# A change to a kernel

A Trainium2 kernel in raw Bass. Each change is traced through the code before it is run; then its result is given, and at the end why.

## The inputs

The reference program's inputs, by name, type and shape:

~~~text
x: float32 [16, 128, 256]
ctx_2048: float32 [16, 128, 256]
mask_BxS2_ff1: float32 [16, 128]
L0_attn_Wq: float32 [256, 256]
L0_attn_bq: float32 [256]
L0_attn_Bq: float32 [16, 256]
L0_attn_Aq: float32 [256, 16]
L0_attn_Wk: float32 [256, 256]
L0_attn_bk: float32 [256]
L0_attn_Bk: float32 [16, 256]
L0_attn_Ak: float32 [256, 16]
L0_attn_Wv: float32 [256, 256]
L0_attn_bv: float32 [256]
L0_attn_Bv: float32 [16, 256]
L0_attn_Av: float32 [256, 16]
L0_attn_Wo: float32 [256, 256]
L0_attn_bo: float32 [256]
L0_attn_Bo: float32 [16, 256]
L0_attn_Ao: float32 [256, 16]
L0_xattn_ssm_kernel: float32 [16, 256]
L0_xattn_D: float32 [16]
L0_ffn_W: float32 [256, 256]
L0_ffn_gate_w: float32 [8, 256]
L0_ffn_A: float32 [8, 16, 256]
L0_ffn_B: float32 [8, 256, 16]
L1_attn_W_K: float32 [16, 128, 256]
L1_attn_W_Q: float32 [16, 128, 256]
L1_attn_W_V: float32 [16, 128, 256]
L1_attn_W_O: float32 [256, 2048]
L1_xattn_Wq: float32 [256, 256]
L1_xattn_bq: float32 [256]
L1_xattn_Wk: float32 [256, 256]
L1_xattn_bk: float32 [256]
L1_xattn_Wv: float32 [256, 256]
L1_xattn_bv: float32 [256]
L1_xattn_Wqf: float32 [64, 16]
L1_xattn_Wkf: float32 [64, 16]
L1_xattn_Wo: float32 [256, 256]
L1_xattn_bo: float32 [256]
L1_ffn_sim_matrix: float32 [256, 32]
L1_ffn_gates: float32 [32]
L1_ffn_w_q: float32 [32, 64, 256]
L1_ffn_w_k: float32 [32, 64, 256]
L1_ffn_w_v: float32 [32, 64, 256]
L1_ffn_o_weights: float32 [32, 64, 256]
~~~

## The kernel

This version passes the check below. Parts that the changes do not touch are left out, as marked.

~~~python
from contextlib import ExitStack
import concourse.bass as bass
from concourse import mybir
F32 = mybir.dt.float32
F32R = mybir.dt.float32r
ALU = mybir.AluOpType
ACT = mybir.ActivationFunctionType
AX = mybir.AxisListType.X
P = 128
NB = 16
G = 4
NG = NB // G
D = 256
DC = D // P
GT = G * P
# ... lines 16 to 20 left out
        self.eng, self.sem, self.it, self.per, self.n = eng, sem, it, per, 0
# ... lines 22 to 37 left out
    def sem(self, name):
        self.sems.append(self.nc.alloc_semaphore(name=name))
        return self.sems[-1]
# ... lines 41 to 44 left out
class Norm:
    def __init__(self, pr, ctx):
        nc = pr.nc
        self.nc, self.pr = nc, pr
        sb = lambda n, shape, dt: ctx.enter_context(nc.sbuf_tensor(f"norm_{n}", shape, dt))
# ... lines 50 to 53 left out
        self.xT = (sb("xT_hi", [P, DC, GT], F32R), sb("xT_lo", [P, DC, GT], F32R))
        sem = lambda n: nc.alloc_semaphore(name=f"norm_{n}")
# ... lines 56 to 63 left out
        self.base, self.split_base, self.banks = stage * NG, split_stages * NG, banks
# ... lines 65 to 71 left out
    def vector_stats(self, dve, it):
# ... lines 73 to 83 left out
        nc.vector.tensor_scalar(self.rstd[:], self.meanvar[:, :, 1], EPS, None, ALU.add).then_inc(self.s_var, 1)
# ... lines 85 to 92 left out
    def pool_rstd(self, pool, it):
        pool.wait_ge(self.s_var, self.done(it))
        self.nc.gpsimd.tensor_tensor(self.rstd[:], self.rstd[:], self.pr.minus_half[:], ALU.pow)\
            .then_inc(self.s_pool, 1)
# ... lines 97 to 101 left out
    def hi_chunk(self, act, it, c, bank, hi):
        act.wait_ge(self.s_tr, DC * (self.done(it) - 1) + c + 1)
        self.nc.scalar.copy(hi[:, c, :], bank[:, :]).then_inc(self.s_hi, 1)
    def lo_chunk(self, dve, it, c, bank, hi, lo):
        dve.wait_ge(self.s_hi, DC * (self.done(it) - 1) + c + 1)
        self.nc.vector.tensor_tensor(lo[:, c, :], bank[:, :], hi[:, c, :].bitcast(F32), ALU.subtract)\
            .then_inc(self.s_lo, 1)
    def tensor_transpose(self, pe, it):
        pe.wait_ge(self.s_xn, self.done(it))
        for c in range(DC):
            self.turn_chunk(pe, it, c, self.banks[c])
    def scalar_hi(self, act, it, out=None):
        for c in range(DC):
            self.hi_chunk(act, it, c, self.banks[c], self.xT[0] if out is None else out)
    def vector_lo(self, dve, it):
        for c in range(DC):
            self.lo_chunk(dve, it, c, self.banks[c], *self.xT)
def stage_lora_attention(pr):
    nc, io, x, banks = pr.nc, pr.io, pr.x, pr.banks
    H, HD, R = 16, 16, 16
# ... lines 122 to 129 stand in the diff
        norm = pr.norm
        norm.enter_stage(0, 0, b_p)
        w_raw = sb("w_raw", [P, 4, DC, D])
        lora_a = sb("lora_a", [R, 4, D])
        lora_b = sb("lora_b", [R, 4, D])
        w = (sb("w_hi", [P, 4, DC, D], F32R), sb("w_lo", [P, 4, DC, D], F32R))
        qk_bias = sb("qk_bias", [P, 2, DC])
        q_bias = sb("q_bias", [P, 2, DC])
# ... lines 138 to 175 stand in the diff
        def batch_due(n, after):
            return (n - after) // RG if n >= after and (n - after) % RG == 0 and n - after < N else None
        def wait(eng, event, count):
            if count > 0:
                eng.wait_ge(event, count)
# ... lines 181 to 184 left out
        def _(sp):
            sp.dma_start(lora_b[:], io["l0_b"]).then_inc(lora_loaded, 16)
            sp.dma_start(lora_a[:], io["l0_a"]).then_inc(lora_loaded, 16)
            load_x(sp, 0)
            sp.dma_start(w_raw[:], io["l0_w"]).then_inc(loaded, 16)
# ... lines 190 to 192 left out
            sp.dma_start(pr.kt[:], io["ctx_rev"].rearrange("p a b (h c) -> p a (b h) c", c=CONV_C))\
                .then_inc(pr.conv_loaded, 16)
            sp.dma_start(pr.toep[:], io["toeplitz"]).then_inc(pr.conv_loaded, 16)
            sp.dma_start(pr.skip[:], io["conv_d"]).then_inc(pr.conv_loaded, 16)
            sp.dma_start(pr.anti[:], io["anti"]).then_inc(pr.conv_loaded, 16)
# ... lines 198 to 216 stand in the diff
                                        own[:, :, d:CONV_C], ALU.mult)
# ... lines 218 to 239 stand in the diff
                for c in parts:
                    last = product(nc, bank[:, :], pair(w, slice(None), n, c, slice(m * P, m * P + P)),
                                   pair(xT[t % 2], slice(None), c), c == 0, c == DC - 1)
                if c == DC - 1:
                    last.then_inc(done, 1)
            def values(t, half, bank, parts=range(2)):
                for jj in parts:
                    j = 2 * half + jj
                    for c in range(DC):
                        last = product(nc, bank[:, jj * D:(jj + 1) * D],
                                       pair(xT[t % 2], slice(None), c, slice(j * P, j * P + P)),
                                       pair(w, slice(None), 2, c), jj == 0 and c == 0, c == DC - 1)
                if jj == 1:
                    last.then_inc(v_ps, 1)
# ... lines 254 to 301 stand in the diff
                                  c == 0, c == DC - 1)
                ins.then_inc(o_ps, 1)
            def extra(g, u):
                t = g + 1
                if t == NG:
# ... lines 307 to 314 left out
                    pe.wait_ge(norm.s_lo, DC * norm.split(t))
                    q_or_k(t, 0, 0, b_p[0], q_ps)
                elif u == 3:
                    pe.wait_ge(q_ok, DC * t + 1)
# ... lines 319 to 325 stand in the diff
                elif u == 9:
                    pe.wait_ge(k_ok, DC * t + 1)
                    q_or_k(t, 1, 1, b_p[0], k_ps)
                elif u == 10 and t + 1 < NG:
                    pe.wait_ge(k_ok, DC * t + 2)
                    turn_x(t + 1, 0, b_p[0])
                elif u == 11:
                    if t + 1 < NG:
                        pe.wait_ge(norm.s_lo, DC * norm.split(t) + 1)
                    else:
# ... lines 336 to 349 stand in the diff
            for c in range(DC):
# ... lines 351 to 357 stand in the diff
            pe.wait_ge(w_lo, 2)
            for m in range(DC):
                q_or_k(0, m, 0, b_p[m], q_ps)
            pe.wait_ge(w_lo, 3)
            for m in range(DC):
                pe.wait_ge(q_ok, m + 1)
                q_or_k(0, m, 1, b_p[m], k_ps)
# ... lines 365 to 388 stand in the diff
            act.dma_start(pr.ident[:], io["ident"]).then_inc(loaded, 16)
            act.dma_start(v_bias[:], io["l0_v_bias"]).then_inc(loaded, 16)
            act.dma_start(out_bias[:], io["l0_o_bias"]).then_inc(loaded, 16)
            act.dma_start(qk_bias[:], io["l0_qk_bias"]).then_inc(loaded, 16)
            act.dma_start(parity[:], io["parity"]).then_inc(loaded, 16)
# ... lines 394 to 400 stand in the diff
                act.wait_ge(k_ps, DC * t + m + 1)
                nc.scalar.activation(k[:, t % 2, m, :], bank[:, :], ACT.Identity,
                                     bias=qk_bias[:, 1, m:m + 1]).then_inc(k_ok, 1)
            def keep_v(t, half, bank):
                act.wait_ge(v_ps, 2 * t + half + 1)
                wait(act, av_ps, U * (t - 1))
                src = bank[:, :].rearrange("p (j h e d) -> p j h e d", j=2, e=2, d=HD)
                own = v[:, t % 2, 2 * half:2 * half + 2].rearrange("p j (h e) c -> p j h e c", e=2)
                for e in range(2):
# ... lines 410 to 427 stand in the diff
                    keep_v(g, 1, b_p[0])
                if t == NG:
                    return
                if u == 1:
                    norm.hi_chunk(act, t, 1, b_p[0], xT[t % 2][0])
# ... lines 433 to 440 left out
                elif u == 11 and t + 1 < NG:
                    norm.hi_chunk(act, t + 1, 0, b_p[0], xT[(t + 1) % 2][0])
                elif u == 14:
                    keep_v(t, 0, b_p[1])
            for m, n in enumerate((0, 1, 2, 3)):
                act.wait_ge(w_f32, ORDER.index(n) + 1)
                nc.scalar.copy(w[0][:, n], w_raw[:, n]).then_inc(w_hi, 1)
                if m == 1:
                    for c in range(DC):
                        norm.hi_chunk(act, 0, c, b_p[c], xT[0][0])
            act.wait_ge(qb_ok, 1)
            for m in range(DC):
# ... lines 453 to 491 stand in the diff
                nc.vector.tensor_tensor(x[:, b, :], b_p[1][:, 0:D], x[:, b, :], ALU.add).then_inc(x_ok, 1)
            def extra(g, u):
                t = g + 1
                if t + 1 < NG:
                    if u == STATS_AT:
                        dve.wait_ge(pr.x_loaded[t + 1], 16)
                        norm.vector_stats(dve, t + 1)
                    if u == APPLY_AT:
                        norm.vector_apply(dve, t + 1)
                if t == NG:
                    if u == STATS_AT:
                        dve.wait_ge(x_ok, G)
                        norm.vector_stats(dve, NG)
                    if u == APPLY_AT:
                        norm.vector_apply(dve, NG)
                    if u == 0:
                        dve.wait_ge(pr.conv_loaded, 16 * 4)
                    add_skip(pr, (u,))
            dve.wait_ge(pr.x_loaded[0], 16)
            norm.vector_norm(dve, 0)
# ... lines 512 to 518 stand in the diff
            ins.then_inc(qb_ok, 1)
            for n in range(4):
                if n == 1:
                    for c in range(DC):
                        norm.lo_chunk(dve, 0, c, b_p[c], *xT[0])
                dve.wait_ge(w_hi, n + 1)
# ... lines 525 to 544 stand in the diff
                    norm.lo_chunk(dve, g + 2, 0, b_p[0], *xT[g % 2])
# ... lines 546 to 557 stand in the diff
OFF = [d * CONV_C - d * (d - 1) // 2 for d in range(CONV_C)]
GH = G * CONV_H
def conv_input(pr, i):
    return pr.kt[:, :, bass.ds(i * GH, GH), :]
def conv_products(pr, eng, i, distances=range(1, CONV_C)):
    own = conv_input(pr, i)
    for d in distances:
        last = eng.tensor_tensor(pr.kk[:, :, :, OFF[d]:OFF[d] + CONV_C - d], own[:, :, :, 0:CONV_C - d],
                                 own[:, :, :, d:CONV_C], ALU.mult)
    return last
def conv_squares(pr, eng, i):
    own = conv_input(pr, i)
    return eng.tensor_tensor(pr.kk[:, :, :, 0:CONV_C], own, own, ALU.mult)
# ... lines 571 to 574 left out
def stage_long_conv(pr):
    nc, io, x, banks = pr.nc, pr.io, pr.x, pr.banks
    H, C = CONV_H, CONV_C
# ... lines 578 to 580 left out
    N = G * NPAIR
# ... lines 582 to 584 left out
    with ExitStack() as ctx:
        sb = lambda n, shape, dt=F32: ctx.enter_context(nc.sbuf_tensor(f"lc_{n}", shape, dt))
        sem = lambda n: pr.sem(f"lc_{n}")
        norm = pr.norm
        norm.enter_stage(1, 0, b_n)
        xT = sb("xT", [P, DC, GT])
# ... lines 591 to 596 left out
        yq_ok, slot_ps, x_ok = sem("yq_ready"), sem("slot_turned"), sem("x_updated")
# ... lines 598 to 623 left out
        def _(pe):
# ... lines 625 to 640 left out
            def sum_slots(i):
                for s in range(C):
                    pe.wait_ge(yq_ok, i * C + s + 1)
                    for j in range(G):
                        for half in range(HALF):
                            first = (half * G + j) * H
                            last = nc.tensor.matmul(
# ... lines 648 to 650 left out
                                skip_group_check=True)
                    last.then_inc(slot_ps, 1)
            def group(i, first, last):
                if not last:
                    conv(i + 1)
                if not first:
                    pe.wait_ge(x_ok, i * G)
# ... lines 658 to 667 left out
        def _(act):
# ... lines 669 to 689 left out
            nc.scalar.copy(pr.le_w[0], pr.le_w32[:]).then_inc(pr.le_hi, 1)
            nc.scalar.copy(pr.le_u[0][:], pr.le_u32[:]).then_inc(pr.le_hi, 1)
# ... lines 692 to 700 left out
        def _(dve):
            def add_sums(i):
                dve.wait_ge(slot_ps, (i + 1) * C)
                for j in range(G):
                    nc.vector.tensor_tensor(x[:, i * G + j, :], b_x[j // 2][:, (j % 2) * D:(j % 2) * D + D],
                                            x[:, i * G + j, :], ALU.add).then_inc(x_ok, 1)
            def group(i, first, last):
# ... lines 708 to 713 left out
                if last:
                    dve.wait_ge(x_ok, G)
# ... lines 716 to 735 left out
def stage_lora_experts(pr):
    nc, io, x, banks = pr.nc, pr.io, pr.x, pr.banks
    E, R, TOP, ALPHA = 8, 16, 2, 16.0
    W = D + E * R + E
    b_p, b_o, b_h = banks[0:2], banks[2:6], banks[6:8]
    w, up = pr.le_w, pr.le_u
    with ExitStack() as ctx:
        sb = lambda n, shape, dt=F32: ctx.enter_context(nc.sbuf_tensor(f"le_{n}", shape, dt))
        sem = lambda n: pr.sem(f"le_{n}")
        norm = pr.norm
# ... lines 746 to 749 left out
        prob = sb("prob", [P, NB, E])
# ... lines 751 to 759 left out
        d_ok, e_ok, hw_ok = sem("logits_ready"), sem("exps_ready"), sem("hw_ready")
        h_ps, h_hi, h_lo = sem("hT_in_psum"), sem("hT_hi_ready"), sem("hT_ready")
        o_ps, x_ok = sem("out_in_psum"), sem("x_updated")
# ... lines 763 to 767 left out
        PIECES = (0, 3, 6, 9, 11)
        pieces = [(n, at) for n in range(4) for at in range(0, WIDE_COLS, WIDE_CHUNK)]
        @block.sync
        def _(sp):
            for n, (m, at) in enumerate(pieces):
                if n >= RING:
                    sp.wait_ge(wide_lo, n - RING + 1)
                sp.dma_start(raw[n % RING][:], io["wide_w"][m, :, at:at + WIDE_CHUNK]).then_inc(wide_in[n % RING], 16)
        @block.gpsimd
        def _(pool):
            def low_parts(first, last):
                for n in range(first, last):
                    m, at = pieces[n]
                    hi, lo = [t[:, at:at + WIDE_CHUNK] for t in pr.wide[m]]
                    pool.wait_ge(wide_hi, n + 1)
                    nc.gpsimd.tensor_tensor(lo, raw[n % RING][:], hi.bitcast(F32), ALU.subtract).then_inc(wide_lo, 1)
# ... lines 784 to 790 left out
        def _(pe):
# ... lines 792 to 803 left out
            def turn(it):
                pe.wait_ge(hw_ok, it + 1)
                if it >= 2:
                    pe.wait_ge(h_lo, it - 1)
                for j in range(G):
                    last = nc.tensor.transpose(b_h[it % 2][:, j * P:(j + 1) * P], hw[:, j, :], pr.ident[:])
                last.then_inc(h_ps, 1)
            turn(0)
            for it in range(NG):
# ... lines 813 to 817 left out
                for j in range(G):
                    pe.wait_ge(x_ok, it * G + j + 1)
# ... lines 820 to 822 left out
        def _(act):
            def high_parts(first, last):
                for n in range(first, last):
                    m, at = pieces[n]
                    act.wait_ge(wide_in[n % RING], 16 * (n // RING + 1))
                    nc.scalar.copy(pr.wide[m][0][:, at:at + WIDE_CHUNK], raw[n % RING][:]).then_inc(wide_hi, 1)
            for it in range(NG):
# ... lines 830 to 832 left out
                for j in range(G):
                    act.wait_ge(p_ps, it * G + j + 1)
                    nc.scalar.copy(h[:, it * G + j, :], b_o[j][:, D:D + E * R]).then_inc(h_ok, 1)
            act.wait_ge(d_ok, 1)
            nc.scalar.activation(prob[:], logit[:], ACT.Exp).then_inc(e_ok, 1)
            high_parts(PIECES[NG], len(pieces) - 2)
            for it in range(NG):
# ... lines 840 to 844 left out
                nc.scalar.copy(hT[0][:, it % 2], b_h[it % 2][:, :]).then_inc(h_hi, 1)
# ... lines 846 to 848 left out
        def _(dve):
            def keep(it):
                for j in range(G):
                    dve.wait_ge(h_ok, it * G + j + 1)
                    nc.vector.tensor_tensor(x[:, it * G + j, :], b_o[j][:, 0:D], x[:, it * G + j, :], ALU.add)
                    nc.vector.tensor_copy(logit[:, bass.ds(it * G + j, 1), :],
                                          b_o[j][:, D + E * R:W].unsqueeze(1)).then_inc(main_ok, 1)
            dve.sem_inc(main_ok, G)
            dve.sem_inc(x_ok, G)
# ... lines 858 to 866 left out
            nc.vector.tensor_tensor(logit[:], logit[:], per_e(stat[:, 0, :]), ALU.subtract).then_inc(d_ok, 1)
# ... lines 868 to 885 left out
            def weigh(it):
                nc.vector.tensor_tensor(
                    hw[:].rearrange("p j (e r) -> p (j e) r", e=E),
                    h[:, bass.ds(it * G, G), :].rearrange("p j (e r) -> p (j e) r", e=E),
                    rank[:, bass.ds(it * G, G), :].rearrange("p j e -> p (j e)").unsqueeze(2)
                    .to_broadcast([P, G * E, R]), ALU.mult).then_inc(hw_ok, 1)
            def low(it):
                dve.wait_ge(h_hi, it + 1)
                nc.vector.tensor_tensor(hT[1][:, it % 2], b_h[it % 2][:, :], hT[0][:, it % 2].bitcast(F32),
                                        ALU.subtract).then_inc(h_lo, 1)
# ... lines 896 to 918 left out
def stage_wide_attention(pr):
    nc, io, x, banks = pr.nc, pr.io, pr.x, pr.banks
    H, HD = 16, 128
    VH = 4
    SCALE = HD ** -0.5
    b_p, b_s, b_t, b_z, b_o = banks[0:2], banks[2:4], banks[4], banks[5], banks[6:8]
    with ExitStack() as ctx:
        sb = lambda n, shape, dt=F32: ctx.enter_context(nc.sbuf_tensor(f"wa_{n}", shape, dt))
        sem = lambda n: pr.sem(f"wa_{n}")
        norm = pr.norm
        norm.enter_stage(3, 2, b_p)
        xT = norm.xT
# ... lines 931 to 936 left out
        negmax = sb("negmax", [P, 2, G])
        sums = sb("sums", [P, 2, G])
        rsum = sb("rsum", [P, 2, G])
        prob = sb("prob", [P, 2, G, P])
        probT = sb("probT", [P, 2, G, P])
        z = [t[:].rearrange("p (n t) -> p n t", n=2) for t in pr.le_w_or_z]
        loaded = sem("masks_loaded")
        q_ps, q_ok, k_ps, k_ok = sem("q_in_psum"), sem("q_ready"), sem("k_in_psum"), sem("k_ready")
        v_ps, v_ok = sem("v_in_psum"), sem("v_ready")
        s_ps, masked_ok = sem("scores_in_psum"), sem("scores_masked")
        max_ok, exp_ok = sem("negmax_ready"), sem("exps_ready")
        r_ok, prob_ok = sem("rsum_ready"), sem("probs_ready")
        t_ps, t_ok = sem("probsT_in_psum"), sem("probsT_ready")
        z_ps, z_hi, z_lo = sem("z_in_psum"), sem("z_hi_ready"), sem("z_ready")
        o_ps, x_ok = sem("out_in_psum"), sem("x_updated")
# ... lines 952 to 966 left out
        def _(pool):
            def normalise(n, s):
                pool.wait_ge(r_ok, BASE + n + 1)
                nc.gpsimd.tensor_tensor(prob[:, s], prob[:, s], rsum[:, s, :].unsqueeze(2).to_broadcast([P, G, P]),
                                        ALU.mult).then_inc(prob_ok, 1)
# ... lines 972 to 983 left out
        def _(pe):
            def scores(n, s):
                pe.wait_ge(q_ok, BASE + n + 1)
                pe.wait_ge(k_ok, BASE + n + 1)
                pe.wait_ge(masked_ok, BASE + n - 1)
                for j in range(G):
                    t = slice(j * P, (j + 1) * P)
                    last = nc.tensor.matmul(b_s[s][:, t], q[:, s, t], k[:, s, t], start=True, stop=True)
                last.then_inc(s_ps, 1)
# ... lines 993 to 1019 left out
            def turn(n, s):
                pe.wait_ge(prob_ok, BASE + n + 1)
                pe.wait_ge(t_ok, BASE + n)
                for j in range(G):
                    last = nc.tensor.transpose(b_t[:, j * P:(j + 1) * P], prob[:, s, j, :], pr.ident[:])
                last.then_inc(t_ps, 1)
            def weigh(it, h):
                n = it * H + h
                g, m = divmod(h, VH)
                pe.wait_ge(t_ok, BASE + n + 1)
                pe.wait_ge(v_ok, BASE + it * H + G * (g + 1))
                pe.wait_ge(z_lo, BASE + n)
                for j in range(G):
                    last = nc.tensor.matmul(b_z[:, j * P:(j + 1) * P], v[:, g % 2, j, m * HD:(m + 1) * HD],
                                            probT[:, h % 2, j, :], start=True, stop=True)
                last.then_inc(z_ps, 1)
# ... lines 1036 to 1094 left out
        def _(act):
            def exps(n, s):
                act.wait_ge(max_ok, BASE + n + 1)
                for j in range(G):
                    last = nc.scalar.activation(prob[:, s, j, :], prob[:, s, j, :], ACT.Exp,
                                                bias=negmax[:, s, j:j + 1], scale=SCALE,
                                                accum_out=sums[:, s, j:j + 1])
                last.then_inc(exp_ok, 1)
# ... lines 1103 to 1146 left out
        def _(dve):
            def row_max(n, s, chain):
                dve.wait_ge(s_ps, BASE + n + 1)
                dve.wait_ge(t_ps, BASE + n - 1)
                nc.vector.tensor_tensor(prob[:, s], b_s[s][:, :].rearrange("p (j k) -> p j k", j=G),
                                        causal[:].unsqueeze(1).to_broadcast([P, G, P]), ALU.add)\
                    .then_inc(masked_ok, 1)
                dve.wait_ge(masked_ok, BASE + n + 1)
                chain.done(nc.vector.tensor_reduce(negmax[:, s, :], prob[:, s], AX, ALU.max))
                nc.vector.tensor_scalar(negmax[:, s, :], negmax[:, s, :], -SCALE, None, ALU.mult)\
                    .then_inc(max_ok, 1)
# ... lines 1158 to 1161 left out
            def inverse_sums(n, s):
                dve.wait_ge(exp_ok, BASE + n + 1)
                dve.wait_ge(prob_ok, BASE + n - 1)
                nc.vector.reciprocal(rsum[:, s, :], sums[:, s, :]).then_inc(r_ok, 1)
# ... lines 1166 to 1216 left out
        sb = lambda c, n, shape, dt=F32: c.enter_context(nc.sbuf_tensor(n, shape, dt))
        pr.le_w_or_z = (sb(ctx, "le_w_or_z_hi", [P, 2 * GT], F32R), sb(ctx, "le_w_or_z_lo", [P, 2 * GT], F32R))
        pr.le_w = [t[:, 0:DC * W].rearrange("p (c n) -> p c n", c=DC) for t in pr.le_w_or_z]
        pr.le_u = (sb(ctx, "le_u_hi", [P, D], F32R), sb(ctx, "le_u_lo", [P, D], F32R))
        pr.le_order = sb(ctx, "le_order", [P, 8])
# ... lines 1222 to 1234 left out
        pr.wide = [tuple(sb(ctx, f"wide{n}_{part}", [P, WIDE_COLS], F32R) for part in ("hi", "lo"))
                   for n in range(4)]
# ... lines 1237 to 1239 left out
def linear_attention(pr, ctx, mix):
    nc, io, x, banks = pr.nc, pr.io, pr.x, pr.banks
    H, HD, F = 16, 16, 64
    RG = 4
    T = H // 2
    VW = 2 * HD
    b_p, b_v, b_f, b_kv, b_nd = banks[0], banks[1], pr.psum[:, 2:2 + RG, :], banks[6], banks[7]
    sb = lambda n, shape, dt=F32: ctx.enter_context(nc.sbuf_tensor(f"li_{n}", shape, dt))
    both = lambda n, shape: (sb(f"{n}_hi", shape, F32R), sb(f"{n}_lo", shape, F32R))
    sem = lambda n: pr.sem(f"li_{n}")
    norm = pr.norm
# ... lines 1251 to 1256 left out
    v_bias = sb("v_bias", [P, D])
    out_bias = sb("out_bias", [P, D])
# ... lines 1259 to 1271 left out
    oT = both("oT", [P, 2, DC, P])
# ... lines 1273 to 1283 left out
    nd_ps, o_ok = sem("num_den_in_psum"), sem("o_ready")
    den_ok, ot_hi, ot_lo = sem("den_ready"), sem("oT_hi_ready"), sem("oT_ready")
    o_ps, xb_ok, x_ok = sem("out_in_psum"), sem("x_biased"), sem("x_updated")
# ... lines 1287 to 1289 left out
    def wait(eng, event, count):
        if count > 0:
            eng.wait_ge(event, count)
# ... lines 1293 to 1303 left out
    def gpsimd_program(pool):
# ... lines 1305 to 1307 left out
        def add_bias(t):
            pool.wait_ge(norm.s_xn, norm.done(t))
            for j in range(G):
                own = x[:, t * G + j, :]
                ins = nc.gpsimd.tensor_tensor(own, own, out_bias[:], ALU.add)
            ins.then_inc(xb_ok, 1)
# ... lines 1314 to 1324 left out
    def tensor_program(pe):
# ... lines 1326 to 1345 left out
        def query_features(t, m):
# ... lines 1347 to 1349 left out
            for r in range(RG):
                rows = slice(32 * r, 32 * r + 32)
                last = nc.tensor.matmul(b_f[:, r, :], wf[rows, 0, :], qT[rows, m, :], start=True, stop=True)
            last.then_inc(qf_ps, 1)
        def key_features(n):
# ... lines 1355 to 1358 left out
            for m in range(DC):
                for r in range(RG):
                    rows = slice(32 * r, 32 * r + 32)
# ... lines 1362 to 1373 left out
        def numerators_and_denominators(n):
# ... lines 1375 to 1378 left out
            for part in range(2):
                for m in range(DC):
                    for r in range(RG):
                        at = (part * DC + m) * P
# ... lines 1383 to 1578 left out
        def divide(n, chain):
            dve.wait_ge(den_ok, n + 1)
            chain.done(nc.vector.reciprocal(rden[:], den[:]))
            wait(dve, ot_hi, n)
            nc.vector.tensor_tensor(o[:].rearrange("p c t -> p (c t)"), b_nd[:, 0:D], rden[:], ALU.mult)\
                .then_inc(o_ok, 1)
# ... lines 1585 to 1662 left out
class ExpertMix:
    E, H, K = 32, 64, 16
    RG = P // E
    LOW = -3e38
    def __init__(self, pr, ctx):
        nc = pr.nc
        self.nc, self.pr = nc, pr
        E, H, RG = self.E, self.H, self.RG
        sb = lambda n, shape, dt=F32: ctx.enter_context(nc.sbuf_tensor(f"em_{n}", shape, dt))
        sem = lambda n: pr.sem(f"em_{n}")
        self.w = sb("w", [P, 2, 4096])
        self.xT = sb("xT", [P, DC, NB, P])
# ... lines 1675 to 1687 left out
        self.ones = sb("ones", [P, NB])
# ... lines 1689 to 1706 left out
        self.exp_in, self.exp_ok = sem("exp_in"), sem("exp_ready")
        self.r_ok, self.rT_ps, self.rT_ok = sem("routing_ready"), sem("routingT_in_psum"), sem("routingT_ready")
        self.v_ps, self.o_ps = sem("mix_v_in_psum"), sem("mix_o_in_psum")
        self.v_ok = [sem("mix_v_kept_act"), sem("mix_v_kept_vec")]
        self.o_ok = [sem("mix_o_kept_act"), sem("mix_o_kept_vec")]
        self.h_ps, self.h_ok = sem("hT_in_psum"), [sem("hT_kept_act"), sem("hT_kept_vec")]
        self.out_ps, self.x_ok, self.stored = sem("out_in_psum"), sem("x_updated"), sem("stored")
# ... lines 1714 to 1717 left out
        half = NB * P
# ... lines 1719 to 1738 left out
        half = self.pr.minus_half
# ... lines 1740 to 1781 left out
        c, half = divmod(n, 2)
        own = self.pr.banks[n].rearrange("p (h g b) -> p h g b", h=8, g=self.RG)
# ... lines 1784 to 1796 left out
    def tensor_program(self, pe):
        nc, pr, banks = self.nc, self.pr, self.pr.banks
        E, H = self.E, self.H
        ident, norm, xT, rep = pr.ident, pr.norm, self.xT, self.rep
# ... lines 1801 to 1873 left out
        norm = self.pr.norm
# ... lines 1875 to 1880 left out
        nc, banks = self.nc, self.pr.banks
# ... lines 1882 to 1903 left out
    def vector_program(self, dve):
        nc, x, banks = self.nc, self.pr.x, self.pr.banks
        E, RG = self.E, self.RG
# ... lines 1907 to 2001 left out
def build(nc, io, stages):
    pr = Program(nc, io)
    with ExitStack() as ctx:
        pr.x = ctx.enter_context(nc.sbuf_tensor("x", [P, NB, D], F32))
        pr.ident = ctx.enter_context(nc.sbuf_tensor("ident", [P, P], F32))
        pr.wait_slot = ctx.enter_context(nc.sbuf_tensor("wait_slot", [1, 1], F32))
        pr.minus_half = ctx.enter_context(nc.sbuf_tensor("minus_half", [P, G], F32))
        pr.psum = ctx.enter_context(nc.psum_tensor("bank", [P, 8, 512], F32))
        pr.banks = [pr.psum[:, n, :] for n in range(8)]
        pr.norm = Norm(pr, ctx)
        pr.h_or_w = ctx.enter_context(nc.sbuf_tensor("h_or_w", [P, 2 * DC * D + 2 * 512], F32))
        pr.x_loaded = [pr.sem(f"x_loaded{t}") for t in range(NG)]
        pr.const_ok = pr.sem("consts_ready")
        pr.conv_loaded = nc.alloc_semaphore(name="conv_consts_loaded")
        pr.le_loaded = nc.alloc_semaphore(name="le_weights_loaded")
        pr.le_hi = nc.alloc_semaphore(name="le_weights_hi")
        pr.w_loaded = nc.alloc_semaphore(name="li_w_loaded")
# ... lines 2019 to 2025 left out
def kernel(**inputs):
# ... lines 2027 to 2039 left out
    rows = (16 * np.array(heads)[:, None] + np.arange(16)).reshape(-1)
# ... lines 2041 to 2080 left out
    for name, v in r.items():
        v = np.ascontiguousarray(v)
        arrays[f"in_{name}"] = v
        io[name] = nc.dram_tensor(f"in_{name}", v.shape, mybir.dt.from_np(v.dtype), kind="ExternalInput").ap()
    io["out"] = nc.dram_tensor("out_x", (NB, P, D), F32, kind="ExternalOutput").ap()
# ... lines 2086 to 2088 left out
~~~

## The check

Each version is built for the chip and then run in the instruction-level simulator with its race detector on. The run must end, and the outputs must be finite and agree with the reference within bounds. A version can fail by a data race, a semaphore race, a deadlock, NaN or inf, wrong values, a read of memory that it has not written, or a refusal by the build. The simulator fills memory that was never written with NaN and refuses most reads of bytes that still belong to an earlier tile. The race detector takes semaphore waits and drains, with what follows from them, as order. Queue order serves between TensorE's matmuls and transposes, except in the row-tile case below; on another engine it does not order a compute instruction's write after an earlier compute instruction's read, whatever the distance. It also counts as data races, when nothing orders them, two engines on one PSUM bank and 32-partition quadrant, reads included; two matmuls from different row tiles of one tiling mode into one bank and quadrant; and two Pool instructions in which different Q7 cores both read or both write the same 16 partitions, the cores being counted from each operand's start partition. A wait on an engine's compute instruction covers its earlier compute instructions. Most reads of SBUF or PSUM bytes last written under another tensor's name are refused, padding included.

## Change 1, to the kernel above

~~~diff
--- before.py
+++ after.py
@@ -122,8 +122,10 @@
     RG = 4
     U = G * RG
     N = NG * U
+    NPH = N // 2
     LORA = 0.5
-    b_p, b_s, b_t, b_v = banks[0:2], banks[2:6], banks[6], banks[7]
+    b_p, b_s, b_e, b_v = banks[0:2], banks[2:4], banks[4:6], banks[6:8]
+    b_w = banks[2:6]
     with ExitStack() as ctx:
         sb = lambda n, shape, dt=F32: ctx.enter_context(nc.sbuf_tensor(f"la_{n}", shape, dt))
         sem = lambda n: pr.sem(f"la_{n}")
@@ -138,38 +140,41 @@
         v_bias = sb("v_bias", [P, DC])
         out_bias = sb("out_bias", [P, D])
         parity = sb("parity", [P, 2])
-        q = sb("q", [P, 2, 2, DC, GT])
+        ident_r = sb("ident_r", [P, P], F32R)
+        ones = sb("ones", [P, 2, 2 * HD])
+        q = sb("q", [P, 2, DC, 2, GT])
         k = sb("k", [P, 2, DC, GT])
         VW = 2 * HD
         at = 2 * GH * NPAIR
         v = pr.shared[:, at:at + 2 * G * H * VW].rearrange("p (i j h c) -> p i j h c", i=2, j=G, h=H)
-        NP, NS = 3, 4
-        negmax = sb("negmax", [P, NS, 4])
-        sums = sb("sums", [P, NS, 4])
-        rsum = sb("rsum", [P, NS, 4])
+        NP, NS = 4, 4
+        negmax = sb("negmax", [P, NS, 4], F32R)
         at += 2 * G * H * VW
-        prob, probT = [pr.shared[:, at + 4 * P * n:at + 4 * P * (n + m)].rearrange("p (i s k) -> p i s k", i=m, s=4)
-                       for n, m in ((0, NP), (NP, 2))]
+        probT = pr.shared[:, at:at + 4 * P * NP].rearrange("p (i s k) -> p i s k", i=NP, s=4)
+        rsum = sb("rsum", [P, P])
+        o = sb("o", [P, 2, DC, P])
         oT = (sb("oT_hi", [P, 2, DC, P], F32R), sb("oT_lo", [P, 2, DC, P], F32R))
         xT = [norm.xT, (sb("xT_hi", [P, DC, GT], F32R), sb("xT_lo", [P, DC, GT], F32R))]
         loaded = sem("weights_loaded")
         w_ps, w_f32, w_hi, w_lo = sem("w_in_psum"), sem("w_f32"), sem("w_hi"), sem("w_ready")
         bias_ps, bias_ok, xb_ok = sem("bias_in_psum"), sem("bias_ready"), sem("x_biased")
-        qb_ok = sem("q_bias_ready")
+        qb_ok, ident_ok = sem("q_bias_ready"), sem("ident_r_ready")
         q_ps, q_ok = sem("q_in_psum"), sem("q_ready")
         k_ps, k_ok = sem("k_in_psum"), sem("k_ready")
         v_ps, v_ok = sem("v_in_psum"), sem("v_ready")
-        s_ps, max_ok, exp_ok = sem("scores_in_psum"), sem("negmax_ready"), sem("exps_ready")
-        r_ok, prob_ok = sem("rsum_ready"), sem("probs_ready")
-        t_ps, t_ok = sem("probsT_in_psum"), sem("probsT_ready")
-        av_ps, ot_hi, ot_lo = sem("oT_in_psum"), sem("oT_hi_ready"), sem("oT_ready")
+        s_ps, max_ok = sem("scores_in_psum"), sem("negmax_ready")
+        e_ps, exp_ok = sem("shifted_scoresT_in_psum"), sem("expsT_ready")
+        av_ps, sum_ok = sem("oT_in_psum"), sem("rsum_ready")
+        o_ok, ot_hi, ot_lo = sem("oT_divided"), sem("oT_hi_ready"), sem("oT_ready")
         o_ps, x_ok = sem("out_in_psum"), sem("x_updated")
         v_zero = sem("v_cleared")
         lora_loaded = sem("lora_loaded")
         NLOAD = 6
         block = ctx.enter_context(nc.Block())
-        STATS_AT, APPLY_AT, BIAS_AT = 3, 6, 10
-        HI_AT, PROJECT_AT, ADD_AT = RG + 1, RG + 3, RG + 4
+        STATS_AT, APPLY_AT = 3, 7
+        WEIGH_AT = 4
+        DIVIDE_AT = 6
+        HI_AT, PROJECT_AT, ADD_AT = RG + 5, RG + 7, RG + 8
         ORDER = (2, 0, 1, 3)
         def head(r, s):
             return (r // 2) * 8 + 2 * s + r % 2
@@ -198,19 +203,17 @@
         @block.gpsimd
         def _(pool):
             nc.gpsimd.memset(pr.minus_half[:], -0.5).then_inc(pr.const_ok, 1)
+            nc.gpsimd.memset(ones[:], 0.0).then_inc(v_zero, 1)
             nc.gpsimd.memset(v[:], 0.0).then_inc(v_zero, 1)
+            pool.wait_ge(v_zero, 1)
+            for e in range(2):
+                nc.gpsimd.memset(ones[:, e, e * HD:(e + 1) * HD], 1.0).then_inc(v_zero, 1)
             pool.wait_ge(pr.const_ok, 1)
-            def add_bias(t, j):
+            def add_bias(t):
                 pool.wait_ge(norm.s_xn, norm.done(t))
-                own = x[:, t * G + j, :]
-                nc.gpsimd.tensor_tensor(own, own, out_bias[:], ALU.add).then_inc(xb_ok, 1)
-            def normalise(n):
-                pool.wait_ge(r_ok, n + 1)
-                own = prob[:, n % NP]
-                nc.gpsimd.tensor_tensor(own, own, rsum[:, n % NS, :].unsqueeze(2).to_broadcast([P, 4, P]), ALU.mult)\
-                    .then_inc(prob_ok, 1)
-            PIECES = [(d, half) for d in range(CONV_C) for half in range(2)]
-            FIRST = N - U - len(PIECES)
+                for j in range(G):
+                    own = x[:, t * G + j, :]
+                    nc.gpsimd.tensor_tensor(own, own, out_bias[:], ALU.add).then_inc(xb_ok, 1)
             def conv_piece(d, half):
                 own = conv_input(pr, 0)[:, half]
                 nc.gpsimd.tensor_tensor(pr.kk[:, half, :, OFF[d]:OFF[d] + CONV_C - d], own[:, :, 0:CONV_C - d],
@@ -218,22 +221,17 @@
             norm.pool_rstd(pool, 0)
             norm.pool_rstd(pool, 1)
             pool.wait_ge(bias_ok, 1)
-            for j in range(G):
-                add_bias(0, j)
-            normalise(0)
-            for n in range(N - 1):
-                g, u = divmod(n, U)
-                normalise(n + 1)
-                if g + 2 < NG and u == STATS_AT:
-                    norm.pool_rstd(pool, g + 2)
-                if g + 1 < NG and BIAS_AT <= u < BIAS_AT + G:
-                    add_bias(g + 1, u - BIAS_AT)
-                if FIRST <= n < FIRST + len(PIECES):
-                    if n == FIRST:
-                        pool.wait_ge(pr.conv_loaded, 16 * 4)
-                    conv_piece(*PIECES[n - FIRST])
-                if g == NG - 1 and u == STATS_AT:
-                    norm.pool_rstd(pool, NG)
+            add_bias(0)
+            add_bias(1)
+            norm.pool_rstd(pool, 2)
+            add_bias(2)
+            norm.pool_rstd(pool, 3)
+            add_bias(3)
+            pool.wait_ge(pr.conv_loaded, 16 * 4)
+            for d in range(CONV_C):
+                for half in range(2):
+                    conv_piece(d, half)
+            norm.pool_rstd(pool, NG)
         @block.tensor
         def _(pe):
             def q_or_k(t, m, n, bank, done, parts=range(DC)):
@@ -254,48 +252,73 @@
             def turn_x(t, c, bank):
                 pe.wait_ge(norm.s_xn, norm.done(t))
                 norm.turn_chunk(pe, t, c, bank)
-            def scores(n):
-                t = n // U
-                if n % U == 0:
-                    pe.wait_ge(q_ok, DC * (t + 1))
-                    pe.wait_ge(k_ok, DC * (t + 1))
-                for d in range(2):
-                    wait(pe, exp_ok, n + d - RG + 1)
+            def place(n):
+                j, r = divmod(n % U, RG)
+                return (n // U) % 2, slice(j * P, (j + 1) * P), slice(32 * r, 32 * r + 32)
+            def score(n, s):
+                i, own, rows = place(n)
+                m, e = divmod(s, 2)
+                last = nc.tensor.matmul(b_s[n % 2][:, s * P:(s + 1) * P], q[rows, i, m, e, own], k[rows, i, m, own],
+                                        start=True, stop=True)
+                if s == 3:
+                    last.then_inc(s_ps, 1)
+            def score_turned(n, m):
+                i, own, rows = place(n)
+                nc.tensor.matmul(b_e[n % 2][:, 2 * m * P:2 * (m + 1) * P].rearrange("p (e t) -> p e t", e=2),
+                                 k[rows, i, m, own], q[rows, i, m, :, own], start=(m == 0), stop=False,
+                                 skip_group_check=True)
+            def subtract_max(n):
                 for s in range(4):
-                    m, e = divmod(s, 2)
+                    last = nc.tensor.matmul(b_e[n % 2][:, s * P:(s + 1) * P],
+                                            negmax[:, n % NS, s:s + 1].to_broadcast([P, P]), ident_r[:],
+                                            start=False, stop=(s == 3), skip_group_check=True)
+                last.then_inc(e_ps, 1)
+            def phase(p):
+                a = 2 * p
+                if p < NPH and a % U == 0:
+                    pe.wait_ge(q_ok, DC * (a // U + 1))
+                    pe.wait_ge(k_ok, DC * (a // U + 1))
+                if 0 < p:
+                    pe.wait_ge(max_ok, a)
+                if 1 < p:
+                    pe.wait_ge(exp_ok, a - 2)
+                for m in range(DC):
+                    for e in range(2):
+                        if p < NPH:
+                            for d in range(2):
+                                score(a + d, 2 * m + e)
+                        if 0 < p and e == 0:
+                            for d in range(2):
+                                score_turned(a - 2 + d, m)
+                if 0 < p:
                     for d in range(2):
-                        j, r = divmod((n + d) % U, RG)
-                        rows = slice(32 * r, 32 * r + 32)
-                        last = nc.tensor.matmul(b_s[r][:, s * P:(s + 1) * P],
-                                                q[rows, t % 2, e, m, j * P:(j + 1) * P],
-                                                k[rows, t % 2, m, j * P:(j + 1) * P], start=True, stop=True)
-                        if s == 3:
-                            last.then_inc(s_ps, 1)
-            def turn(n):
-                pe.wait_ge(prob_ok, n + 1)
-                wait(pe, t_ok, n)
-                for s in range(4):
-                    last = nc.tensor.transpose(b_t[:, s * P:(s + 1) * P], prob[:, n % NP, s, :], pr.ident[:])
-                last.then_inc(t_ps, 1)
+                        subtract_max(a - 2 + d)
             def weigh(n):
                 t = n // U
                 j, r = divmod(n % U, RG)
-                pe.wait_ge(t_ok, n + 1)
+                p, d = divmod(n, 2)
+                bank = b_v[p % 2]
+                pe.wait_ge(exp_ok, n + 1)
                 if r == 0:
                     pe.wait_ge(v_ok, 2 * t + j // 2 + 1)
-                    wait(pe, ot_lo, n // RG)
+                if d == 0:
+                    wait(pe, o_ok, p - 1)
                 for s in range(4):
-                    last = nc.tensor.matmul(b_v[VW * s:VW * s + VW, r // 2 * P:r // 2 * P + P],
-                                            v[:, t % 2, j, head(r, s), :], probT[:, n % 2, s, :],
-                                            start=(r == 0), stop=(r == RG - 1), skip_group_check=True)
+                    rows = slice(VW * s, VW * s + VW)
+                    nc.tensor.matmul(bank[rows, 0:P], v[:, t % 2, j, head(r, s), :], probT[:, n % NP, s, :],
+                                     start=(d == 0), stop=(d == 1), skip_group_check=True)
+                for s in range(4):
+                    rows = slice(VW * s, VW * s + VW)
+                    last = nc.tensor.matmul(bank[rows, P:2 * P], ones[:, d, :], probT[:, n % NP, s, :],
+                                            start=False, stop=(d == 1), skip_group_check=True)
                 last.then_inc(av_ps, 1)
             def project(b):
                 g, j = divmod(b, G)
                 pe.wait_ge(ot_lo, b + 1)
                 wait(pe, x_ok, b)
-                if j == 0 and g + 1 < NG:
-                    pe.wait_ge(q_ok, DC * (g + 1) + 2)
-                if j == 2 and g + 1 < NG:
+                if j == 3 and g + 2 < NG:
+                    pe.wait_ge(q_ok, DC * (g + 2) + 2)
+                if j == 1 and g + 1 < NG:
                     pe.wait_ge(v_ok, 2 * (g + 1) + 1)
                 for c in range(DC):
                     ins = product(nc, b_p[1][:, 0:D], pair(oT, slice(None), b % 2, c), pair(w, slice(None), 3, c),
@@ -319,7 +342,7 @@
                     q_or_k(t, 0, 1, b_p[0], k_ps, (0,))
                 elif u == 5:
                     pe.wait_ge(v_ok, 2 * t)
-                    wait(pe, x_ok, G * g)
+                    wait(pe, x_ok, G * g - 1)
                     q_or_k(t, 1, 0, b_p[1], q_ps)
                 elif u == 7:
                     q_or_k(t, 0, 1, b_p[0], k_ps, (1,))
@@ -336,14 +359,14 @@
                         pe.wait_ge(k_ok, DC * t + 2)
                     values(t, 1, b_p[0], (0,))
                 elif u == 13:
-                    pe.wait_ge(x_ok, G * g + 2)
+                    pe.wait_ge(x_ok, G * g + 1)
                     values(t, 0, b_p[1])
                 elif u == 15:
                     values(t, 1, b_p[0], (1,))
             pe.wait_ge(lora_loaded, 16 * 2)
             for n in ORDER:
                 for c in range(DC):
-                    last = nc.tensor.matmul(b_s[n][:, c * D:(c + 1) * D], lora_b[:, n, c * P:(c + 1) * P],
+                    last = nc.tensor.matmul(b_w[n][:, c * D:(c + 1) * D], lora_b[:, n, c * P:(c + 1) * P],
                                             lora_a[:, n, :], start=True, stop=True)
                 last.then_inc(w_ps, 1)
             pe.wait_ge(loaded, 16 * NLOAD)
@@ -351,7 +374,7 @@
                 turn_x(0, c, b_p[c])
             pe.wait_ge(w_f32, 4)
             for c in range(DC):
-                last = nc.tensor.matmul(b_t[:, 0:D], v_bias[:, c:c + 1].to_broadcast([P, P]), w_raw[:, 3, c, :],
+                last = nc.tensor.matmul(b_v[0][:, 0:D], v_bias[:, c:c + 1].to_broadcast([P, P]), w_raw[:, 3, c, :],
                                         start=(c == 0), stop=(c == DC - 1))
             last.then_inc(bias_ps, 1)
             pe.wait_ge(norm.s_lo, DC * norm.split(0))
@@ -365,24 +388,24 @@
             for half in range(2):
                 pe.wait_ge(k_ok, half + 1)
                 values(0, half, b_p[half])
-            scores(0)
-            scores(2)
+            phase(0)
             pe.wait_ge(v_ok, 1)
             turn_x(1, 0, b_p[0])
+            pe.wait_ge(ident_ok, 1)
+            phase(1)
             pe.wait_ge(w_lo, 4)
             pe.wait_ge(bias_ok, 1)
-            for n in range(N + ADD_AT):
-                g, u = divmod(n, U)
-                if n < N:
-                    turn(n)
-                    if n % 2 == 0 and n + RG < N:
-                        scores(n + RG)
-                if 1 <= n <= N:
-                    weigh(n - 1)
+            pe.wait_ge(v_zero, 4)
+            for n in range(WEIGH_AT, N + PROJECT_AT):
+                g, u = divmod(n - WEIGH_AT, U)
+                if n % 2 == 0 and n <= N:
+                    phase(n // 2)
+                if n - WEIGH_AT < N:
+                    weigh(n - WEIGH_AT)
                 b = batch_due(n, PROJECT_AT)
                 if b is not None:
                     project(b)
-                if n < N:
+                if n - WEIGH_AT < N:
                     extra(g, u)
         @block.scalar
         def _(act):
@@ -394,7 +417,7 @@
             def keep_q(t, m, bank):
                 act.wait_ge(q_ps, DC * t + m + 1)
                 for e in range(2):
-                    last = nc.scalar.activation(q[:, t % 2, e, m, :], bank[:, :], ACT.Identity,
+                    last = nc.scalar.activation(q[:, t % 2, m, e, :], bank[:, :], ACT.Identity,
                                                 bias=q_bias[:, e, m:m + 1], scale=parity[:, e:e + 1])
                 last.then_inc(q_ok, 1)
             def keep_k(t, m, bank):
@@ -410,18 +433,14 @@
                     last = nc.scalar.copy(own[:, :, :, e, e * HD:(e + 1) * HD], src[:, :, :, e])
                 last.then_inc(v_ok, 1)
             def exps(n):
-                act.wait_ge(max_ok, n + 1)
-                wait(act, t_ps, n - NP + 1)
-                for s in range(4):
-                    last = nc.scalar.activation(prob[:, n % NP, s, :], b_s[n % RG][:, s * P:(s + 1) * P], ACT.Exp,
-                                                bias=negmax[:, n % NS, s:s + 1],
-                                                accum_out=sums[:, n % NS, s:s + 1])
-                last.then_inc(exp_ok, 1)
+                act.wait_ge(e_ps, n + 1)
+                wait(act, av_ps, n - NP + 1)
+                nc.scalar.activation(probT[:, n % NP, :, :], b_e[n % 2][:, :].rearrange("p (s k) -> p s k", s=4),
+                                     ACT.Exp).then_inc(exp_ok, 1)
             def keep_o(b):
-                act.wait_ge(av_ps, RG * (b + 1))
+                act.wait_ge(o_ok, DC * (b + 1))
                 wait(act, o_ps, b - 1)
-                nc.scalar.copy(oT[0][:, b % 2, :, :], b_v[:, 0:D].rearrange("p (c t) -> p c t", c=DC))\
-                    .then_inc(ot_hi, 1)
+                nc.scalar.copy(oT[0][:, b % 2, :, :], o[:, b % 2, :, :]).then_inc(ot_hi, 1)
             def extra(g, u):
                 t = g + 1
                 if u == 0 and 0 < g:
@@ -453,39 +472,41 @@
                 keep_q(0, m, b_p[m])
             for m in range(DC):
                 keep_k(0, m, b_p[m])
-            act.wait_ge(v_zero, 1)
+            nc.scalar.copy(ident_r[:], pr.ident[:]).then_inc(ident_ok, 1)
+            act.wait_ge(v_zero, 4)
             for half in range(2):
                 keep_v(0, half, b_p[half])
+            norm.hi_chunk(act, 1, 0, b_p[0], xT[1][0])
             exps(0)
             exps(1)
-            norm.hi_chunk(act, 1, 0, b_p[0], xT[1][0])
-            for n in range(N + ADD_AT):
-                g, u = divmod(n, U)
+            for n in range(WEIGH_AT, N + HI_AT):
+                g, u = divmod(n - WEIGH_AT, U)
+                if n - 2 < N:
+                    exps(n - 2)
                 b = batch_due(n, HI_AT)
                 if b is not None:
                     keep_o(b)
-                if n < N:
+                if n - WEIGH_AT < N:
                     extra(g, u)
-                if n + 2 < N:
-                    exps(n + 2)
         @block.vector
         def _(dve):
             def row_max(n):
                 dve.wait_ge(s_ps, n + 1)
-                nc.vector.tensor_reduce(negmax[:, n % NS, :], b_s[n % RG][:, :].rearrange("p (s k) -> p s k", s=4),
+                wait(dve, e_ps, n - NS + 1)
+                nc.vector.tensor_reduce(negmax[:, n % NS, :], b_s[n % 2][:, :].rearrange("p (s k) -> p s k", s=4),
                                         AX, ALU.max, negate=True).then_inc(max_ok, 1)
-            def inverse_sums(n):
-                dve.wait_ge(exp_ok, n + 1)
-                nc.vector.reciprocal(rsum[:, n % NS, :], sums[:, n % NS, :]).then_inc(r_ok, 1)
-            def keep_probT(n):
-                dve.wait_ge(t_ps, n + 1)
-                wait(dve, av_ps, n - 1)
-                nc.vector.tensor_copy(probT[:, n % 2, :, :], b_t[:, :].rearrange("p (s k) -> p s k", s=4))\
-                    .then_inc(t_ok, 1)
+            def divide(p):
+                b, c = divmod(p, 2)
+                dve.wait_ge(av_ps, 2 * (p + 1))
+                wait(dve, o_ok, p)
+                nc.vector.reciprocal(rsum[:], b_v[p % 2][:, P:2 * P]).then_inc(sum_ok, 1)
+                wait(dve, ot_lo, b - 1)
+                dve.wait_ge(sum_ok, p + 1)
+                nc.vector.tensor_tensor(o[:, b % 2, c, :], b_v[p % 2][:, 0:P], rsum[:], ALU.mult).then_inc(o_ok, 1)
             def o_rest(b):
                 dve.wait_ge(ot_hi, b + 1)
-                nc.vector.tensor_tensor(oT[1][:, b % 2, :, :], b_v[:, 0:D].rearrange("p (c t) -> p c t", c=DC),
-                                        oT[0][:, b % 2, :, :].bitcast(F32), ALU.subtract).then_inc(ot_lo, 1)
+                nc.vector.tensor_tensor(oT[1][:, b % 2, :, :], o[:, b % 2, :, :], oT[0][:, b % 2, :, :].bitcast(F32),
+                                        ALU.subtract).then_inc(ot_lo, 1)
             def update(b):
                 dve.wait_ge(xb_ok, b + 1)
                 dve.wait_ge(o_ps, b + 1)
@@ -512,7 +533,7 @@
             dve.wait_ge(loaded, 16 * NLOAD)
             for m, n in enumerate(ORDER):
                 dve.wait_ge(w_ps, m + 1)
-                nc.vector.scalar_tensor_tensor(w_raw[:, n], b_s[n][:, :].rearrange("p (c o) -> p c o", c=DC),
+                nc.vector.scalar_tensor_tensor(w_raw[:, n], b_w[n][:, :].rearrange("p (c o) -> p c o", c=DC),
                                                LORA, w_raw[:, n], ALU.mult, ALU.add).then_inc(w_f32, 1)
             for e in range(2):
                 ins = nc.vector.tensor_scalar(q_bias[:, e, :], qk_bias[:, 0, :], parity[:, e:e + 1], None, ALU.mult)
@@ -525,20 +546,19 @@
                 nc.vector.tensor_tensor(w[1][:, n], w_raw[:, n], w[0][:, n].bitcast(F32), ALU.subtract)\
                     .then_inc(w_lo, 1)
             dve.wait_ge(bias_ps, 1)
-            nc.vector.tensor_tensor(out_bias[:], b_t[:, 0:D], out_bias[:], ALU.add).then_inc(bias_ok, 1)
+            nc.vector.tensor_tensor(out_bias[:], b_v[0][:, 0:D], out_bias[:], ALU.add).then_inc(bias_ok, 1)
             dve.wait_ge(pr.x_loaded[1], 16)
             norm.vector_norm(dve, 1)
             row_max(0)
             row_max(1)
-            inverse_sums(0)
+            norm.lo_chunk(dve, 1, 0, b_p[0], *xT[1])
             row_max(2)
-            norm.lo_chunk(dve, 1, 0, b_p[0], *xT[1])
-            for n in range(N + ADD_AT + 1):
-                g, u = divmod(n, U)
-                if n + 1 < N:
-                    inverse_sums(n + 1)
-                if n + 3 < N:
-                    row_max(n + 3)
+            row_max(3)
+            for n in range(WEIGH_AT, N + ADD_AT):
+                g, u = divmod(n - WEIGH_AT, U)
+                if n % 2 == 0 and n < N:
+                    row_max(n)
+                    row_max(n + 1)
                 if u == 1 and g + 1 < NG:
                     norm.lo_chunk(dve, g + 1, 1, b_p[0], *xT[(g + 1) % 2])
                 if u == 11 and g + 2 < NG:
@@ -546,12 +566,12 @@
                 b = batch_due(n, HI_AT)
                 if b is not None:
                     o_rest(b)
-                if n < N:
-                    keep_probT(n)
+                if n % 2 == 0 and 0 <= n - DIVIDE_AT < N:
+                    divide((n - DIVIDE_AT) // 2)
                 b = batch_due(n, ADD_AT)
                 if b is not None:
                     update(b)
-                if n < N:
+                if n - WEIGH_AT < N:
                     extra(g, u)
 CONV_H, CONV_C = 16, 8
 NPAIR = CONV_C * (CONV_C + 1) // 2
~~~

### Trace

1. Hunks, in order.
- Banks: `b_s`=2,3; `b_e`=4,5; `b_v`=6,7; `b_w`=2..5 for the setup.
- Buffers: `negmax` becomes F32R; `ident_r`, `ones`, `rsum[P,P]` and `o` are new; `q` is relaid; `prob` goes; `probT` gets 4 slots. Semaphores `e_ps`, `sum_ok`, `o_ok`, `ident_ok` are new. WEIGH_AT 4, DIVIDE_AT 6, HI_AT 9, PROJECT_AT 11, ADD_AT 12.
- Pool: memsets of `ones`; `add_bias` per group; no normalise.
- PE: `phase`, `weigh` with sums, new conditions in `project`, x_ok counts in `extra` changed (`G * g - 1`, `G * g + 1`), new main loop.
- ACT: `exps` from `b_e`, `keep_o` from `o`, loop from 4 to N+HI_AT.
- DVE: `row_max`, `divide`, `o_rest` from `o`, loop from 4 to N+ADD_AT.

2. Setup banks. `b_w[n]` uses the same banks 2..5 as before, and PE waits `w_f32` 4 before `phase(0)`. The bias product writes bank 6; `bias_ok` 1 is waited before `weigh(0)` starts there. Closed.

3. `ones`: the first memset increments `v_zero` to 1, `v` to 2, and the two sub-memsets follow `wait_ge(v_zero, 1)` and reach 4. They write disjoint columns. ACT and PE wait for 4. All start at partition 0, so no Q7 core touches another's partitions. Closed.

4. `ident_r`: ACT copies `pr.ident` after `qb_ok`, which DVE raises after `loaded` 16*6. PE waits `ident_ok`. `subtract_max` gives out[key, query] = negmax[query], matching the turned scores. Both operands are F32R. Whether the builder objects to an F32R maximum is not printed; a maximum accumulates nothing.

5. Written bits in `b_e`: `score_turned` m=0 has start=True and clears the whole bank on all quadrants; m=1 has start=False on clear bits and overwrites; the four subtractions add. This agrees with the Trainium skill's PSUM page, where a matmul without `first_mm` adds only where the bit is set. Row tiles: bank 4 sees r=0 in phase 1 and r=2 in phase 2; phase 2 waits `exp_ok` 2, which follows `e_ps` 2. Bank 2 between phases is ordered by `max_ok`. `subtract_max` uses all 128 rows, another tiling mode. Closed.

6. `negmax` slot reuse: `row_max(n)` waits `e_ps` n-3, so `subtract_max(n-4)` is over. `probT` slot: `exps(n)` waits `av_ps` n-3, so `weigh(n-4)` is over. Closed.

7. `weigh`/`divide`: n=2p+d goes to bank 6+p%2. d=0 clears each quadrant with the value product, then the sums overwrite; d=1 adds. `o_ok` p-1 frees the bank of p-2. `rsum` is rewritten after `o_ok` p and read after `sum_ok` p+1. `o[b%2]` waits `ot_lo` b-1. Head parity d equals the column half of `ones[:, d]`. Closed.

8. Pipeline trips. PE n=10: `phase(5)` waits `max_ok` 10 (DVE at n=8) and `exp_ok` 8 (ACT's `exps(7)` at n=9). ACT `exps(8)` at n=10 needs phase 5. No cycle among these.

9. `project`. With `batch_due(n, 11)`, batch b comes at n=11+4b, and u counts n-4, so it comes at 7+4b: b=0 at u=7, b=1 at u=11, b=2 at u=15, b=3 at u=3 of the next group. That is the same u as before the change. The conditions moved, though: from j==0 (q) and j==2 (v) to j==3 and j==1. Who then guards bank 1?

10. b=0. At n=9, u=5, PE runs `q_or_k(t, 1, 0, b_p[1], q_ps)` for t=1 into bank 1. ACT must read it in `keep_q(1, 1, b_p[1])`, raising `q_ok` to 4. At n=11 PE runs `project(0)`, which writes `b_p[1][:, 0:D]` with start=True. The removed wait was `q_ok` DC*1+2=4. What remains: `ot_lo` 1, and before it `exp_ok` 8 and `o_ok`.
- `ot_lo` 1 follows `ot_hi` 1, from `keep_o(0)` at ACT n=9, ahead of `extra(0, 5)`.
- `exp_ok` 8 is `exps(7)`, the first item at ACT n=9.
- DVE's waits up to `o_rest(0)` reach no later ACT instruction.
So nothing covers an ACT instruction in `extra` at u=5 or later. The branch with `keep_q(t, 1)` is left out (lines 433-440). Its neighbours all follow PE by one step (PE 10 and ACT 11, PE 13 and ACT 14, PE 15 and ACT 0), and the removed wait was needed only if the read comes about there, at u=6. At such a place, ACT's read of bank 1 and PE's write are unordered on every schedule: a data race and a bank conflict, which the skill's PSUM page says the hardware does not arbitrate.

11. b=1. At n=15, u=11, `project(1)` has j==1 and waits `v_ok` 2*(0+1)+1=3. Group 0 gave 2. The third comes from `keep_v(1, 0)` after `v_ps` 3, which `values(t, 0, b_p[1])` raises at PE u=13, two trips later in the same queue. The u=11 call `values(t, 1, b_p[0], (0,))` has jj=0 and raises nothing, and comes after `project` anyway. PE blocks on itself: a certain deadlock if the run gets that far.

12. Remaining places. b=3 at u=3 of group 1 waits `q_ok` 6, whose product is at u=5: the same kind of cycle. At u=13, `x_ok` 1 would not cover `update(1)`'s read of bank 1 after `project(1)` at u=11. At u=5 of group 1, `x_ok` 3 would miss `update(3)`. None is reached before step 11.

13. `q` relayout: `keep_q` writes `[m, e]`, and `score` and `score_turned` read `[m, e]`. Group t's `q_ps` follows all turned scores of group t-2 in PE order. Closed.

14. Weighing. Two faults come from conditions shifted by one batch against the schedule. The deadlock at n=15 rests on printed lines alone. The unguarded write of bank 1 at n=11 rests on one unprinted branch position, strongly indicated, and is met four trips earlier by a detector that reports as the accesses happen. The forecast is the data race on bank 1 between `project(0)` and the q copy, with the deadlock at `project(1)` as the close alternative.

Verdict before the run: it fails with a data race (chance of passing: 2 in 100).

### Result

The version failed with a data race.

~~~text
PsumBankConflict: PSUM bank conflict (core 0): PE WRITE(bank) and the earlier Activation READ(bank) both use PSUM bank 1, partitions 0-31, and nothing orders them: the earlier instruction is Activation instruction #38 and engine PE is only synchronized with Activation instructions through #35.
Prior Instruction I-1942 : ACT Activation out=[dt.float32@la_q_set+3584:[[4096, 128], [1, 512]]] in=[dt.float32@bank_set+512:[[4096, 128], [1, 512]], dt.float32@la_q_bias_set+3:[[4, 128], [1, 1]], dt.float32@la_parity_set+1:[[2, 128], [1, 1]], 0] func=ActivationFunctionType.Identity  update:S[la_q_ready]++1
Current Instruction I-431 :  PE Matmult wait:S[la_oT_ready]>=1 out=[dt.float32@bank_set+512:[[4096, 128], [1, 256]]] in=[dt.float32r@la_w_hi_set+1536:[[2048, 128], [1, 256]], dt.float32r@la_oT_hi_set:[[512, 128], [1, 128]]] start_tensor_calc=True stop_tensor_calc=False tile_size=(128, 128) tile_position=(0, 0) 
~~~

## Trying a fix

Step 10 found this fault: I-431 is `project(0)` writing PSUM bank 1, and I-1942, Activation #38, is the second q copy reading it, past the synchronized #35. The restored waits match the unchanged project slots, including those behind steps 11 and 12.

~~~diff
--- before.py
+++ after.py
@@ -317,7 +317,7 @@
                 pe.wait_ge(ot_lo, b + 1)
                 wait(pe, x_ok, b)
-                if j == 3 and g + 2 < NG:
-                    pe.wait_ge(q_ok, DC * (g + 2) + 2)
-                if j == 1 and g + 1 < NG:
+                if j == 0 and g + 1 < NG:
+                    pe.wait_ge(q_ok, DC * (g + 1) + 2)
+                if j == 2 and g + 1 < NG:
                     pe.wait_ge(v_ok, 2 * (g + 1) + 1)
                 for c in range(DC):
@@ -343,5 +343,5 @@
                 elif u == 5:
                     pe.wait_ge(v_ok, 2 * t)
-                    wait(pe, x_ok, G * g - 1)
+                    wait(pe, x_ok, G * g)
                     q_or_k(t, 1, 0, b_p[1], q_ps)
                 elif u == 7:
@@ -360,5 +360,5 @@
                     values(t, 1, b_p[0], (0,))
                 elif u == 13:
-                    pe.wait_ge(x_ok, G * g + 1)
+                    pe.wait_ge(x_ok, G * g + 2)
                     values(t, 0, b_p[1])
                 elif u == 15:
~~~

`project(0)` now waits `q_ok` 4, so the q copy precedes the write. `project(2)` at u=15 waits for the value copy fed at u=13. The `x_ok` counts cover `update(3)` before u=5 and `update(1)` before u=13. All four waits name work from earlier trips, so no cycle appears on the printed lines. The remaining risk is a later fault in unprinted branches or in the rescheduled tail. Chance of passing: 86 in 100.

The patched version passed the check.

The pass confirms the four restored waits together; no hunk was tested alone, and the patched version was not run on a chip. It cures the fault, and gives up only the shifted waits; the new pipeline stays. That the q copy comes from an earlier trip rests on a left-out branch. Moving `HI_AT`, `PROJECT_AT` and `ADD_AT` four trips later would suit the shifted waits; that was not run.

## Why change 1 failed

The deciding rule is the checker's: two engines on one bank and quadrant need an order. Before the change the j=0 wait on `q_ok` gave it, asking for the count that the m=1 copy raises on completion. A chip could be harmed: by the Trainium skill's PSUM page the hardware does not arbitrate a collision, and the write could also replace q data not yet copied (not run).

The trace in hindsight. The forecast was right. Step 10 decided it, by listing what still orders ACT before `project(0)` once the `q_ok` wait is gone. It placed `keep_q` at u=6 by inference; the message confirms that the read lies beyond PE's last synchronization, though not its exact trip. The self-block of step 11 holds on recount, but no run reached it, and the patched version asks for that count at j=2, n=19. The short `x_ok` counts of step 12 and its wait for `q_ok` 6 are likewise gone from the patched version, and none was shown by a run.

To carry over. When a pipeline change shifts the waits that guard a PSUM bank shared by two uses, list the order of writes to that bank by trip, and for each write find the wait that covers the other engine's last read, directly or through another engine, and check that nothing its count needs comes later in the queue that waits.
